# A change to a kernel

A Trainium2 kernel in raw Bass. Each change is traced through the code before it is run; then its result is given, and at the end why.

## The inputs

The reference program's inputs, by name, type and shape:

~~~text
L0_attn_x: float32 [8, 512, 512]
L0_attn_Wq: float32 [512, 2048]
L0_attn_Wk: float32 [512, 2048]
L0_attn_Wv: float32 [512, 2048]
L0_attn_Wg: float32 [512, 48]
L0_attn_Wo: float32 [2048, 512]
L0_ffn_W_r: float32 [512, 1]
L0_ffn_b_r: float32 [1]
L0_ffn_W1: float32 [512, 2048]
L0_ffn_b1: float32 [2048]
L0_ffn_W2: float32 [2048, 512]
L0_ffn_b2: float32 [512]
L0_ffn_position_ids: int32 [4, 1024]
L0_ffn_cache_position: int32 [1024]
~~~

## The kernel

This version passes the check below. Parts that the changes do not touch are left out, as marked.

~~~python
import numpy as np
import concourse.bass as bass
from concourse import mybir
from concourse.alu_op_type import AluOpType as ALU
B, N, D = 8, 512, 512
H, HD = 16, 128
BS = 64
NB = N // BS
WIN = 64
DFF = 4 * 512
KTOP = int(0.125 * 1024)
EPS = 1e-5
NEG = -1e30
P = 128
T = N // P
C = D // P
FT = DFF // P
EARLY = 4
# ... lines 19 to 27 left out
def consts():
    half = HD // 2
    inv = (np.float32(1.0) / np.float32(BASE) ** (np.arange(half, dtype=np.float32) / np.float32(half))).astype(np.float32)
    th = (np.arange(N, dtype=np.float32)[:, None] * inv[None, :]).astype(np.float32)
# ... lines 32 to 44 left out
    before = np.where(p[:, None] < p[None, :], 1.0, 0.0)
# ... lines 46 to 56 left out
class Region:
    def __init__(self, nc, at):
        self.nc, self.at = nc, at
    def __call__(self, name, shape, dt=F32):
        n = 4
        for s in shape[1:]:
            n *= s
        t = self.nc.alloc_sbuf_tensor_at(name, shape, dt, offset=self.at)
        self.at += -(-n // 32) * 32
        return t
def f32(ap):
    return ap.bitcast(F32)
def build(nc, x, wq, wk, wv, wg, wo, wr, br, w1, b1, w2, b2, rope_d, misc_d, late_d, out):
    keep = Region(nc, -(-nc.sbuf_base // 32) * 32)
    misc = keep("misc", [P, MISCW])
    gates = keep("gates", [P, H * B, 3, T])
    xt_at = keep.at
    xt_hi = keep("xt_hi", [P, B, C, N], F32R)
    xt_lo = keep("xt_lo", [P, B, C, N], F32R)
    phase = keep.at
    banks = [nc.alloc_psum_tensor(f"bank{i}", [P, 512], F32) for i in range(8)]
    o_dram = nc.dram_tensor("o_scratch", [H * B, P, N], F32, kind="Internal").ap()
# ... lines 79 to 81 left out
    qkv = Region(nc, phase)
    weights = Weights(nc, qkv, wq, wk, wv)
    phase = qkv.at
    normalise(nc, phase, banks, misc, m, gates, xt_hi, xt_lo, x, wg, misc_d, weights)
    chunks = Chunks(nc, Region(nc, xt_at), wo, o_dram)
    attend(nc, phase, banks, m, gates, xt_hi, xt_lo, weights, rope_d, o_dram, chunks)
    project_and_route(nc, xt_at, chunks, banks, m, late_d, x, wr, br, w1, b1, w2, b2, out)
class Weights:
    def __init__(self, nc, r, wq, wk, wv):
        self.nc = nc
        self.raw = [r(f"w_raw{k}", [P, C, HD]) for k in range(3)]
# ... lines 93 to 96 left out
        self.split = [nc.alloc_semaphore(f"w{k}_split") for k in range(3)]
    def load(self, sp, h):
        for k in range(3):
            if not isinstance(h, int):
                sp.wait_ge(self.split[k], h * 2)
            sp.dma_start(self.raw[k][:], self.dram[k][:, :, bass.ds(h * HD, HD)]).then_inc(self.loaded[k], 16)
    def high(self, act, h, k):
        act.wait_ge(self.loaded[k], h * 16 + 16)
        self.nc.scalar.activation(self.hi[k][:], self.raw[k][:], ACT.Copy).then_inc(self.split[k], 1)
    def low(self, eng, ops, h, k):
        eng.wait_ge(self.split[k], h * 2 + 1)
        ops.tensor_tensor(self.lo[k][:], self.raw[k][:], f32(self.hi[k][:]), ALU.subtract).then_inc(self.split[k], 1)
def normalise(nc, phase, banks, misc, m, gates, xt_hi, xt_lo, x, wg, misc_d, weights):
    r = Region(nc, phase)
    gates_v = gates[:].rearrange("p (h b) r t -> p h b r t", b=B)
    xin = r("xin", [P, 2, T, D])
    z = r("z", [P, T, D])
# ... lines 114 to 120 left out
    ge = r("ge", [P, N])
# ... lines 122 to 124 left out
    S = nc.alloc_semaphore
# ... lines 126 to 132 left out
    def steps(eng, body):
        body(0, 0, True, False, False)
        body(1, 1, True, True, False)
        with eng.Fori(1, B // 2) as pair:
            for s in range(2):
                body(pair * 2 + s, s, True, True, True)
        body(B, 0, False, True, True)
        body(B + 1, 1, False, False, True)
    with nc.Block() as block:
        @block.sync
        def _(sp):
# ... lines 144 to 151 left out
            weights.load(sp, 0)
# ... lines 153 to 158 left out
        def _(dve):
            def body(i, s, stat, split, gate):
# ... lines 161 to 170 left out
                if split:
# ... lines 172 to 205 left out
        def _(act):
            def body(i, s, stat, split, gate):
                if stat:
                    act.wait_ge(stat_step, i * NSTAT + 9)
                    nc.scalar.activation(sd[:], ve[:], ACT.Sqrt).then_inc(sd_ready, 1)
                if isinstance(i, int) and i == 0:
                    act.wait_ge(wg_loaded, 16)
                    nc.scalar.activation(wg_hi[:], wg_raw[:], ACT.Copy).then_inc(wg_split, 1)
                if split:
                    for c in range(C):
                        act.wait_ge(xt_transposed, (i - 1) * C + c + 1)
                        nc.scalar.activation(xt_hi[:, bass.ds(i - 1, 1), c, :], banks[c][:, :], ACT.Copy).then_inc(xt_hi_ready, 1)
                if gate:
                    act.wait_ge(g_projected, i - 1)
                    nc.scalar.activation(ge[:, :], banks[4][:, :], ACT.Sigmoid).then_inc(g_squashed, 1)
                if stat:
                    act.wait_ge(stat_step, i * NSTAT + NSTAT)
                    for t in range(T):
                        nc.scalar.activation(z[:, t], xin[:, s, t], ACT.Identity, bias=minus[:, t:t + 1],
                                             scale=y[:, t:t + 1]).then_inc(z_ready, 1)
            steps(act, body)
            for k in range(3):
                weights.high(act, 0, k)
        @block.tensor
        def _(pe):
            def body(i, s, stat, split, gate):
                if gate:
                    pe.wait_ge(g_squashed, i - 1)
                    if not stat:
                        pe.wait_ge(g_step, (i - 4) * NG + T)
                    for t in range(T):
                        last = nc.tensor.transpose(banks[5 + s][:, t * P:(t + 1) * P], ge[:, t * P:(t + 1) * P], m("ident"))
                    last.then_inc(g_transposed, 1)
                if stat:
                    pe.wait_ge(z_ready, i * T + T)
                    for c in range(C):
                        for t in range(T):
                            last = nc.tensor.transpose(banks[c][:, t * P:(t + 1) * P], z[:, t, c * P:(c + 1) * P], m("ident"))
                        last.then_inc(xt_transposed, 1)
                if split:
                    pe.wait_ge(xt_lo_ready, i * C)
                    for c in range(C):
                        for w, v in ((wg_hi, xt_hi), (wg_hi, xt_lo), (wg_lo, xt_hi)):
                            last = nc.tensor.matmul(banks[4][:, :], w[:, c, :], v[:, bass.ds(i - 1, 1), c, :],
                                                    start=(c == 0 and w is wg_hi and v is xt_hi), stop=(c == C - 1 and w is wg_lo))
                    last.then_inc(g_projected, 1)
# ... lines 252 to 254 left out
def attend(nc, phase, banks, m, gates, xt_hi, xt_lo, weights, rope_d, o_dram, chunks):
    r = Region(nc, phase)
    rope = r("rope", [P, 2, N])
    s_full = [r(f"s_full{k}", [P, N]) for k in range(2)]
    s_swap = [r(f"s_swap{k}", [P, N]) for k in range(2)]
    qk_hi = [r(f"qk_hi{k}", [P, N], F32R) for k in range(2)]
    qk_lo = [r(f"qk_lo{k}", [P, N], F32R) for k in range(2)]
    cosed = [r(f"cosed{k}", [P, N]) for k in range(2)]
    vt = r("vt", [P, N])
# ... lines 264 to 269 left out
    o_sb = r("o_sb", [P, N])
# ... lines 271 to 278 left out
    assert r.at <= nc.sbuf_usable_end, r.at
# ... lines 280 to 282 left out
    S = nc.alloc_semaphore
    rope_loaded = S("rope_loaded")
    w_hi, w_lo, w_split = weights.hi, weights.lo, weights.split
# ... lines 286 to 310 left out
    def steps(eng, body, start=lambda h: None, spare=lambda: None):
# ... lines 312 to 314 left out
        with eng.Fori(2, B - 1) as b:
            body(b, b, True, True, True, False)
        with eng.Fori(1, H) as h:
            body(h * B - 1, B - 1, True, True, True, h)
            start(h)
            with eng.Fori(0, B - 1) as b:
# ... lines 321 to 325 left out
    with nc.Block() as block:
        @block.sync
        def _(sp):
# ... lines 329 to 332 left out
            def body(u, b, project, score, end, split):
                if split is not False:
                    weights.load(sp, split)
                if project:
                    swap(u, 0)
                    swap(u, 1)
                if end:
                    sp.wait_ge(out_evacuated, u)
                    sp.dma_start(o_dram[bass.ds(u - 2, 1)].rearrange("o p n -> p (o n)"), o_sb[:]).then_inc(out_slot_free, 16)
            sp.dma_start(rope[:].rearrange("p a n -> p (a n)"), rope_d).then_inc(rope_loaded, 16)
            def load_chunks():
                sp.wait_ge(projected[2], H * B)
                chunks.load_first(sp, 0)
# ... lines 346 to 348 left out
        def _(pool):
# ... lines 350 to 361 left out
            def body(u, b, project, score, end, split):
                if project:
                    for k in range(2):
                        turn_cos(u, k)
                        if split is not False:
                            weights.low(pool, nc.gpsimd, split, k)
                    for part in (turn_sin, low):
                        for k in range(2):
                            part(u, k)
                    if split is not False:
                        weights.low(pool, nc.gpsimd, split, 2)
# ... lines 373 to 375 left out
            steps(pool, body, spare=lambda: chunks.low(pool, 0, 0, 1))
        @block.tensor
        def _(pe):
# ... lines 379 to 387 left out
            def body(u, b, project, score, end, split):
# ... lines 389 to 407 left out
                if end:
# ... lines 409 to 413 left out
                    for bank, js in ((6, (0,)), (7, (1,)), (4, (2, 3))):
                        at = 0
                        for j in js:
                            for t in range(j, T):
                                last = nc.tensor.transpose(banks[bank][:, at:at + P],
                                                           probs[:, E1OFF[t] + j * P:E1OFF[t] + (j + 1) * P], m("ident"))
                                at += P
# ... lines 421 to 432 left out
                if end:
                    n = 0
                    for j in range(T):
# ... lines 436 to 438 left out
                        w = N - PTQ0[j]
                        for v, p in ((v_hi, pt_hi), (v_hi, pt_lo), (v_lo, pt_hi)):
                            last = nc.tensor.matmul(banks[6][:, PTQ0[j]:N], v[:, j, :], p[:, PTOFF[j]:PTOFF[j] + w],
# ... lines 442 to 449 left out
        def _(act):
# ... lines 451 to 456 left out
            def split_weights(h, k):
                act.wait_ge(projected[k], h * B)
                weights.high(act, h, k)
            def high(u, k):
                act.wait_ge(roped[k], u + 1)
                if not (isinstance(u, int) and u == 0):
                    act.wait_ge(scores_ready, u * T)
                nc.scalar.activation(qk_hi[k][:], s_full[k][:], ACT.Copy).then_inc(hi_done[k], 1)
# ... lines 465 to 482 left out
            def body(u, b, project, score, end, split):
                for k in range(2):
                    if project:
                        evacuate(u, k)
                    if split is not False:
                        split_weights(split, k)
                if end:
                    for g in range(3):
                        pt_high(u, g)
                if score:
                    for t in (3, 2):
                        exp_of_row(u, t)
                        exp_of_window(u, t)
                if project:
                    high(u, 0)
                    if score:
                        act.wait_ge(v_transposed, u)
                    evacuate(u, 2)
                if score:
                    exp_of_row(u, 1)
                    exp_of_window(u, 1)
                if end:
                    act.wait_ge(out_ready, u - 1)
                    act.wait_ge(out_slot_free, (u - 2) * 16 + 16)
                    nc.scalar.activation(o_sb[:], banks[6][:, :], ACT.Copy).then_inc(out_evacuated, 1)
                if project:
                    high(u, 1)
                if score:
                    act.wait_ge(cmp_step, (u - 1) * NC + 3)
                    nc.scalar.activation(sc, sc, ACT.Exp).then_inc(exp_cmp, 1)
                    exp_of_row(u, 0)
                    exp_of_window(u, 0)
                    act.wait_ge(v_transposed, u)
                    nc.scalar.activation(v_hi[:].rearrange("p t d -> p (t d)"), banks[7][:, :], ACT.Copy).then_inc(v_hi_done, 1)
                if split is not False:
                    split_weights(split, 2)
            steps(act, body, spare=lambda: chunks.high_first(act, 0))
        @block.vector
        def _(dve):
# ... lines 522 to 541 left out
            def mix(t, part, to):
                b0, b1 = part
                nb = b1 - b0
                e = banks[t][:, b0 * BS:b1 * BS].rearrange("p (n s) -> p n s", s=BS)
                return nc.vector.scalar_tensor_tensor(out=to.rearrange("p (n s) -> p n s", s=BS), in0=e, scalar=coef[:, 1, t:t + 1],
                                                      in1=cb[:, t, b0:b1].rearrange("p (n o) -> p n o", o=1).to_broadcast([P, nb, BS]),
# ... lines 548 to 560 left out
            def body(u, b, project, score, end, split):
# ... lines 562 to 613 left out
            nc.vector.memset(f32(pt_lo[:, PTOFF[3]:PTOFF[3] + P]), 0.0).then_inc(zeros_set, 1)
            nc.vector.memset(sc, 0.0).then_inc(zeros_set, 1)
            nc.vector.tensor_copy(ident_h[:], m("ident")).then_inc(zeros_set, 1)
            nc.vector.tensor_copy(causal_h[:], m("causal")).then_inc(zeros_set, 1)
            dve.wait_ge(zeros_set, 5)
            steps(dve, body, spare=lambda: chunks.low_wo(dve, 0))
class Chunks:
    def __init__(self, nc, r, wo, o_dram):
        self.nc = nc
# ... lines 623 to 631 stand in the diff
        self.wo_v = wo.rearrange("(k g p) d -> k p g d", p=P, g=self.G)
        S = nc.alloc_semaphore
        self.raw_loaded = [S("raw_loaded0"), S("raw_loaded1")]
        self.hi_split, self.lo_split, self.chunk_used = S("hi_split"), S("lo_split"), S("chunk_used")
        self.wo_hi_split, self.wo_lo_split = S("wo_hi_split"), S("wo_lo_split")
    def load_first(self, sp, k):
        if k:
            sp.wait_ge(self.wo_lo_split, k)
        sp.dma_start(self.o_raw[0][:], self.wo_v[k]).then_inc(self.raw_loaded[0], 16)
        if k:
            sp.wait_ge(self.lo_split, k)
        sp.dma_start(self.o_raw[1][:], self.o_v[:, k * self.G:(k + 1) * self.G, 0, :]).then_inc(self.raw_loaded[1], 16)
    def high_first(self, act, k):
        act.wait_ge(self.raw_loaded[0], k * 16 + 16)
        self.nc.scalar.activation(self.wo_hi[:, k * self.G:(k + 1) * self.G, :], self.o_raw[0][:], ACT.Copy).then_inc(self.wo_hi_split, 1)
        act.wait_ge(self.raw_loaded[1], k * 16 + 16)
        if k >= 2:
            act.wait_ge(self.chunk_used, k + 1)
        self.nc.scalar.activation(self.o_hi[k % 2][:], self.o_raw[1][:], ACT.Copy).then_inc(self.hi_split, 1)
    def low_wo(self, dve, k):
        dve.wait_ge(self.wo_hi_split, k + 1)
        self.nc.vector.tensor_tensor(self.wo_lo[:, k * self.G:(k + 1) * self.G, :], self.o_raw[0][:],
                                     f32(self.wo_hi[:, k * self.G:(k + 1) * self.G, :]), ALU.subtract).then_inc(self.wo_lo_split, 1)
    def low(self, pool, b, k, slot):
        pool.wait_ge(self.hi_split, b * self.K + k + 1)
        self.nc.gpsimd.tensor_tensor(self.o_lo[k % 2][:], self.o_raw[slot][:], f32(self.o_hi[k % 2][:]),
                                     ALU.subtract).then_inc(self.lo_split, 1)
def project_and_route(nc, at, chunks, banks, m, late_d, x, wr, br, w1, b1, w2, b2, out):
    r = Region(nc, chunks.end)
    zsel_hi = r("zsel_hi", [P, C, B * P], F32R)
    zsel_lo = r("zsel_lo", [P, C, B * P], F32R)
    place = r("place", [P, B, N], F32R)
    weight = r("weight", [P, B, T])
    base_dram = nc.dram_tensor("base_scratch", [B, P, T, D], F32, kind="Internal").ap()
    G, K, wo_hi, wo_lo = chunks.G, chunks.K, chunks.wo_hi, chunks.wo_lo
    o_raw, o_hi, o_lo, o_v = chunks.o_raw, chunks.o_hi, chunks.o_lo, chunks.o_v
    raw_loaded, hi_split, lo_split, chunk_used = chunks.raw_loaded, chunks.hi_split, chunks.lo_split, chunks.chunk_used
    wo_lo_split = chunks.wo_lo_split
    xin = r("xin2", [P, T, D])
    x1 = r("x1", [P, T, D])
    z2 = r("z2", [P, T, D])
    wr_all = r("wr_all", [P, D])
    late = r("late", [P, 3 * P])
    before, slots, ones = (late[:, k * P:(k + 1) * P] for k in range(3))
    junk = r("junk", [P, D])
    diag = r("diag", [P, N])
# ... lines 678 to 681 left out
    wraw, wcol, count, sel, unsel, selcum, slot_sb = (r(k, [P, T]) for k in ("wraw", "wcol", "count", "sel", "unsel", "selcum", "slot_sb"))
    assert r.at <= nc.sbuf_usable_end, r.at
    S = nc.alloc_semaphore
    small_loaded = S("small_loaded")
    x_loaded, acc_ready, x1_ready = S("x2_loaded"), S("acc_ready"), S("x1_ready")
    step, sd_ready, z2_ready = S("route_step"), S("sd2_ready"), S("z2_ready")
    diag_ready, row_ready, sel_ready, slot_ready = S("diag_ready"), S("row_ready"), S("sel_ready"), S("slot_ready")
    onehot_ready, zsel_ready, place_ready = S("onehot_ready"), S("zsel_ready"), S("place_ready")
    zsel_hi_done, zsel_lo_done, place_done = S("zsel_hi_done"), S("zsel_lo_done"), S("place_done")
# ... lines 691 to 704 stand in the diff
            def load_o(b, k):
                sp.wait_ge(lo_split, b * K + k - 1)
                sp.dma_start(o_raw[k % 2][:], o_v[:, k * G:(k + 1) * G, bass.ds(b, 1), :].rearrange("p g o n -> p (g o) n"))\
                    .then_inc(raw_loaded[k % 2], 16)
            def load_x(b):
                sp.wait_ge(x1_ready, b * T + 1)
# ... lines 711 to 720 stand in the diff
                sp.wait_ge(base_ready, b * T + T)
                sp.dma_start(base_dram[bass.ds(b, 1)].rearrange("o p t d -> p (o t) d"), x1[:]).then_inc(base_stored, 16)
            for k in range(1, K):
                chunks.load_first(sp, k)
                if k == 1:
                    sp.dma_start(wr_all[:], wr.rearrange("d o -> o d").to_broadcast([P, D])).then_inc(small_loaded, 16)
                    sp.dma_start(late[:], late_d).then_inc(small_loaded, 16)
                    sp.dma_start(br_all[:], br.rearrange("(o d) -> o d", o=1).to_broadcast([P, 1])).then_inc(small_loaded, 16)
# ... lines 729 to 734 stand in the diff
        def _(act):
            def high(b, k):
                act.wait_ge(raw_loaded[k % 2], b * 32 + (k // 2) * 16 + 48)
                act.wait_ge(chunk_used, b * K + k + 1)
# ... lines 739 to 755 stand in the diff
                                     ACT.Copy).then_inc(zsel_hi_done, 1)
                act.wait_ge(place_ready, b + 1)
                nc.scalar.activation(place[:, bass.ds(b, 1), :], banks[7][:, :], ACT.Copy).then_inc(place_done, 1)
# ... lines 759 to 764 stand in the diff
        def _(pool):
            nc.gpsimd.memset(y[:], 0.0).then_inc(chunk_used, 1)
            nc.gpsimd.memset(yy[:], 0.0).then_inc(chunk_used, 1)
            nc.gpsimd.memset(sd[:], 0.0).then_inc(x1_ready, 1)
            nc.gpsimd.memset(ve[:], 0.0).then_inc(base_stored, 16)
            for k in range(1, K):
                chunks.low(pool, 0, k, 1)
            with pool.Fori(0, B - 1) as b:
                for k in range(K):
                    chunks.low(pool, b + 1, k, k % 2)
            first, rest = ex_gpsimd(pool)
            for f in range(EARLY):
                first(f)
# ... lines 778 to 788 stand in the diff
                    for g in range(G):
                        for o, w in ((o_hi, wo_hi), (o_hi, wo_lo), (o_lo, wo_hi)):
                            last = nc.tensor.matmul(banks[t][:, :], o[k % 2][:, g, t * P:(t + 1) * P], w[:, k * G + g, :],
                                                    start=(k == 0 and n == 0), stop=(k == K - 1 and n == 3 * G - 1))
# ... lines 793 to 818 stand in the diff
                        last = nc.tensor.matmul(banks[6][:, c * P:(c + 1) * P], z2[:, t, c * P:(c + 1) * P], onehot[:, t, :],
                                                start=(t == 0), stop=(t == T - 1))
                last.then_inc(zsel_ready, 1)
                for t in range(T):
# ... lines 823 to 831 stand in the diff
            batches(pe, body)
            rest()
        @block.vector
        def _(dve):
            v = nc.vector
            def body(b, more):
                at = [0]
                def after():
                    dve.wait_ge(step, b * NS + at[0])
                def did(ins):
                    ins.then_inc(step, 1)
                    at[0] += 1
                dve.wait_ge(x_loaded, b * 16 + 16)
                dve.wait_ge(base_stored, b * 16 + 16)
                for t in range(T):
                    if t < T - 1:
                        dve.wait_ge(acc_ready, b * (T - 1) + t + 1)
                    else:
                        dve.wait_ge(chunk_used, b * K + K + 2)
                    v.tensor_tensor(x1[:, t], xin[:, t], banks[t][:, :], ALU.add).then_inc(x1_ready, 1)
                for t in range(T):
                    dve.wait_ge(x1_ready, b * T + t + 2)
                    did(v.bn_stats(stats[:, t], x1[:, t]))
                after()
                v.memset(yy[:], 0.0)
                for t in range(T):
# ... lines 858 to 863 stand in the diff
                did(v.tensor_tensor(yy[:], y[:], y[:], ALU.mult))
                after()
                did(v.tensor_tensor(yy[:], yy[:], ve[:], ALU.mult))
                after()
                did(v.tensor_scalar(yy[:], yy[:], -0.5, 1.5, ALU.mult, ALU.add))
                after()
                did(v.tensor_tensor(y[:], yy[:], y[:], ALU.mult))
# ... lines 871 to 876 stand in the diff
                    after()
# ... lines 878 to 892 stand in the diff
                    did(v.tensor_scalar(junk[:], banks[4 if more else 6][:, :], wcol[:, t:t + 1], None, ALU.is_ge, ALU.add,
                                        accum_out=count[:, t:t + 1]))
                after()
                did(v.tensor_scalar(sel[:], count[:], float(KTOP), None, ALU.is_lt))
                after()
                did(v.tensor_copy(selcum[:, 1:2], sel[:, 0:1]))
                v.tensor_scalar(unsel[:], sel[:], -1.0, 1.0, ALU.mult, ALU.add).then_inc(step, 1)
                at[0] += 1
                after()
                did(v.tensor_tensor(selcum[:, 2:3], selcum[:, 1:2], sel[:, 1:2], ALU.add))
# ... lines 903 to 909 stand in the diff
                dve.wait_ge(slot_ready, b + 1)
                did(v.tensor_copy(slot_sb[:], banks[5 if more else 6][:, 0:T]))
                after()
# ... lines 913 to 920 stand in the diff
                assert at[0] == NS, (at[0], NS)
            v.memset(selcum[:], 0.0)
            for k in range(1, K):
                chunks.low_wo(dve, k)
# ... lines 925 to 947 stand in the diff
    bias_loaded = S("bias_loaded")
    w_loaded = [S("w12_loaded0"), S("w12_loaded1")]
    w1_hi_done, w1_lo_done, w2_hi_done, w2_lo_done = S("w1_hi_done"), S("w1_lo_done"), S("w2_hi_done"), S("w2_lo_done")
    hid_ready, gelu_done, hid_hi_done, hid_lo_done = S("hid_ready"), S("gelu_done"), S("hid_hi_done"), S("hid_lo_done")
    step_done, ffacc_ready, ff_ready = S("step_done"), S("ffacc_ready"), S("ff_ready")
    ff_hi_done, ff_lo_done = S("ff_hi_done"), S("ff_lo_done")
    spread_ready, final_ready = S("spread_ready"), S("final_ready")
    base_loaded = [S(f"base_loaded{s}") for s in range(NBASE)]
    stored = [S(f"stored{s}") for s in range(NBASE)]
    def spread_bank(n):
        return 6 + n % 2 if n < GB * T else 4 + n % T
    def early(f, body):
        body(f // 2, f % 2, f, f == 0, False)
    def tiles(eng, g, body):
        if g:
            for f in range(FT):
                body(g * FT // 2 + f // 2, f % 2, f, f == 0, f == FT - 1)
            return
        with eng.Fori(EARLY // 2, FT // 2 - 1) as pair:
            for s in range(2):
                body(pair, s, pair * 2 + s, False, False)
        for s in range(2):
            body(FT // 2 - 1, s, FT - 2 + s, False, s == 1)
    def sync(sp):
        def load(pair, s, f, first, last):
            if isinstance(pair, int) and pair % (FT // 2) == 0:
                return
            load_ahead(pair, s, f)
        def load_ahead(pair, s, f):
            if not (isinstance(pair, int) and pair == 0):
                sp.wait_ge(w1_lo_done, pair * 2 + s - 1)
                sp.wait_ge(w2_lo_done, pair * 2 + s - 1)
            sp.dma_start(w1_raw[s][:].rearrange("p (c f) -> p c f", c=C), w1_v[:, :, bass.ds(f * P, P)]).then_inc(w_loaded[s], 16)
            sp.dma_start(w2_raw[s][:], w2_v[bass.ds(f, 1)].rearrange("o p d -> p (o d)")).then_inc(w_loaded[s], 16)
        def load_base(n):
# ... lines 983 to 985 left out
            if t == 0:
                sp.wait_ge(base_stored, 16 * (b + 2))
            sp.dma_start(base[b % NBASE][:, t], base_dram[b, :, t]).then_inc(base_loaded[b % NBASE], 16)
        def store(n):
            b, t = divmod(n, T)
            sp.wait_ge(final_ready, n + 1)
            sp.dma_start(out[b, t * P:(t + 1) * P, :], base[b % NBASE][:, t]).then_inc(stored[b % NBASE], 16)
        def load_and_store(pair, s, f, first, last):
            load(pair, s, f, first, last)
            if f >= 3:
                store(f - 3)
            for n in [f + T] if f < FT // 2 else [2 * f - FT // 2 + T, 2 * f - FT // 2 + T + 1]:
                if n < (B - 2) * T:
# ... lines 999 to 1005 stand in the diff
                        sp.dma_start(b1_sb[:], b1).then_inc(bias_loaded, 16)
# ... lines 1007 to 1012 stand in the diff
            for n in range(T):
                load_base(n)
            tiles(sp, 1, load_and_store)
            for n in range((B - 2) * T, (B - 1) * T):
                load_base(n)
            for n in range(FT - 3, FT):
                store(n)
            for n in range((B - 1) * T, B * T):
                load_base(n)
            for n in range(FT, B * T):
# ... lines 1023 to 1026 left out
    def gpsimd(pool):
        def low(pair, s, f, first, last):
            for raw, hi, lo, hi_done, lo_done in ((w1_raw, w1_hi, w1_lo, w1_hi_done, w1_lo_done),
                                                  (w2_raw, w2_hi, w2_lo, w2_hi_done, w2_lo_done)):
                pool.wait_ge(hi_done, pair * 2 + s + 1)
                nc.gpsimd.tensor_tensor(lo[s][:], raw[s][:], f32(hi[s][:]), ALU.subtract).then_inc(lo_done, 1)
        def rest():
            for g in range(NG):
                tiles(pool, g, low)
        return lambda f: early(f, low), rest
    def scalar(act):
        def high(which, pair, s):
            raw, hi, done = ((w1_raw, w1_hi, w1_hi_done), (w2_raw, w2_hi, w2_hi_done))[which]
            act.wait_ge(w_loaded[s], pair * 32 + 32)
            if not (isinstance(pair, int) and pair == 0):
                act.wait_ge((hid_ready, step_done)[which], pair * 2 + s - 1)
            nc.scalar.activation(hi[s][:], raw[s][:], ACT.Copy).then_inc(done, 1)
        def body(pair, s, f, first, last):
            nxt = (pair + s, 1 - s)
            end = last and pair == B * P * FT // (GB * P) // 2 - 1
            if not end:
                high(0, *nxt)
            act.wait_ge(hid_ready, pair * 2 + s + 1)
            nc.scalar.activation(hid[s][:], banks[4 + s][:, :], ACT.Gelu_apprx_tanh, bias=b1_sb[:, bass.ds(f, 1)]).then_inc(gelu_done, 1)
            act.wait_ge(gelu_done, pair * 2 + s + 1)
            nc.scalar.activation(hid_hi[s][:], hid[s][:], ACT.Copy).then_inc(hid_hi_done, 1)
            if not end:
                high(1, *nxt)
        def split_rows(g):
            for q in range(GB):
                act.wait_ge(ff_ready, g * GB + q + 1)
                nc.scalar.activation(ff_hi[:, q], ff[:, q], ACT.Copy).then_inc(ff_hi_done, 1)
        def body_and_rows(pair, s, f, first, last):
            body(pair, s, f, first, last)
            if first:
# ... lines 1062 to 1070 stand in the diff
            tiles(act, 0, body)
            tiles(act, 1, body_and_rows)
            split_rows(1)
        return first, rest
    def tensor(pe):
        def hidden(g, pair, s):
            pe.wait_ge(w1_lo_done, pair * 2 + s + 1)
            k = 0
            for c in range(C):
                for w, z in ((w1_hi, zsel_hi), (w1_hi, zsel_lo), (w1_lo, zsel_hi)):
                    last = nc.tensor.matmul(banks[4 + s][:, :], w[s][:, c * P:(c + 1) * P], z[:, c, g * GB * P:(g + 1) * GB * P],
# ... lines 1082 to 1084 left out
        def spread(b, t):
            n = b * T + t
            pe.wait_ge(ff_lo_done, b + 1)
            if n >= 2:
                pe.wait_ge(final_ready, n - (T - 1) if n >= GB * T + T else min(n - 1, GB * T))
            for k, v in enumerate((ff_hi, ff_lo)):
                last = nc.tensor.matmul(banks[spread_bank(n)][:, :], place[:, b, t * P:(t + 1) * P], v[:, b % GB],
                                        start=(k == 0), stop=(k == 1))
            last.then_inc(spread_ready, 1)
        def step(g, pair, s, f, first, last):
            if not last:
                hidden(g, pair + s, 1 - s)
            elif g + 1 < NG:
                pe.wait_ge(zsel_lo_done, B)
                pe.wait_ge(place_done, B)
                hidden(g + 1, pair + s, 1 - s)
            if g:
                for n in range(f - 1 if f else 0, f + 1 if last else f):
                    spread((g - 1) * GB + n // T, n % T)
                if first:
                    pe.wait_ge(ff_ready, g * GB)
            pe.wait_ge(w2_lo_done, pair * 2 + s + 1)
            pe.wait_ge(hid_lo_done, pair * 2 + s + 1)
            for q in range(GB):
                for k, (h, w) in enumerate(((hid_hi, w2_hi), (hid_hi, w2_lo), (hid_lo, w2_hi))):
                    ins = nc.tensor.matmul(banks[q][:, :], h[s][:, q * P:(q + 1) * P], w[s][:],
                                           start=(first and k == 0), stop=(last and k == 2))
                if last and q < GB - 1:
                    ins.then_inc(ffacc_ready, 1)
            ins.then_inc(step_done, 1)
        def first(f):
            if f == 0:
                pe.wait_ge(zsel_lo_done, GB)
                hidden(0, 0, 0)
            early(f, lambda *at: step(0, *at))
        def rest():
            tiles(pe, 0, lambda *at: step(0, *at))
            tiles(pe, 1, lambda *at: step(1, *at))
            for b in range(GB, B):
# ... lines 1124 to 1126 left out
    def vector(dve):
        def low(pair, s, f, first, last):
            dve.wait_ge(hid_hi_done, pair * 2 + s + 1)
            nc.vector.tensor_tensor(hid_lo[s][:], hid[s][:], f32(hid_hi[s][:]), ALU.subtract).then_inc(hid_lo_done, 1)
        def rows(g):
            for q in range(GB):
                if q < GB - 1:
                    dve.wait_ge(ffacc_ready, g * (GB - 1) + q + 1)
                else:
                    dve.wait_ge(step_done, (g + 1) * FT)
                nc.vector.tensor_tensor(ff[:, q], banks[q][:, :], b2_all[:], ALU.add).then_inc(ff_ready, 1)
        def low_rows(g, q):
            dve.wait_ge(ff_hi_done, g * GB + q + 1)
            nc.vector.tensor_tensor(ff_lo[:, q], ff[:, q], f32(ff_hi[:, q]), ALU.subtract).then_inc(ff_lo_done, 1)
        def final(b, t):
# ... lines 1142 to 1145 left out
            nc.vector.scalar_tensor_tensor(out=base[b % NBASE][:, t], in0=banks[spread_bank(n)][:, :], scalar=weight[:, b, t:t + 1],
                                           in1=base[b % NBASE][:, t], op0=ALU.mult, op1=ALU.add).then_inc(final_ready, 1)
        def low_and_final(pair, s, f, first, last):
            low(pair, s, f, first, last)
            if first:
                for q in range(GB):
# ... lines 1152 to 1154 left out
        def rest():
            dve.wait_ge(bias_loaded, 32)
            tiles(dve, 0, low)
            rows(0)
            tiles(dve, 1, low_and_final)
            rows(1)
            low_rows(1, 0)
            for q in range(GB):
                if q + 1 < GB:
                    low_rows(1, q + 1)
                for t in range(T):
                    final(GB + q, t)
# ... lines 1167 to 1170 left out
def given(inputs):
    a = {n: np.ascontiguousarray(inputs[n]) for n in _INS}
    a["L0_ffn_b1"] = np.ascontiguousarray(a["L0_ffn_b1"].reshape(FT, P).T)
    a["rope"], a["misc"], a["late"] = consts()
    return a
def kernel(**inputs):
# ... lines 1177 to 1183 left out
    out = nc.dram_tensor("out", (B, N, D), F32, kind="ExternalOutput").ap()
# ... lines 1185 to 1187 left out
~~~

## The check

Each version is built for the chip and then run in the instruction-level simulator with its race detector on. The run must end, and the outputs must be finite and agree with the reference within bounds. A version can fail by a data race, a semaphore race, a deadlock, NaN or inf, wrong values, a read of memory that it has not written, or a refusal by the build. The simulator fills memory that was never written with NaN and refuses most reads of bytes that still belong to an earlier tile.

## Change 1, to the kernel above

~~~diff
--- before.py
+++ after.py
@@ -623,9 +623,14 @@
         self.G = 4
         self.K = H // self.G
         self.wo_hi, self.wo_lo = r("wo_hi", [P, H, D], F32R), r("wo_lo", [P, H, D], F32R)
-        self.o_raw = [r(f"o_raw{s}", [P, self.G, N]) for s in range(2)]
+        self.raw_at, self.split_at = [0, 0], [0, 0]
+        self.o_raw = [None, None]
+        for s in range(2):
+            self.raw_at[s] = r.at
+            self.o_raw[s] = r(f"o_raw{s}", [P, self.G, N])
         self.o_hi, self.o_lo = [None, None], [None, None]
         for s in range(2):
+            self.split_at[s] = r.at
             self.o_hi[s], self.o_lo[s] = r(f"o_hi{s}", [P, self.G, N], F32R), r(f"o_lo{s}", [P, self.G, N], F32R)
         self.end = r.at
         self.o_v = o_dram.rearrange("(h b) p n -> p h b n", b=B)
@@ -691,14 +696,20 @@
     base_ready, base_stored = S("base_ready"), S("base_stored")
     NS = 4 + 4 + 1 + 5 + T + 1 + 1 + T + 1 + 3 + 1
     def batches(eng, body):
-        with eng.Fori(0, B - 1) as b:
+        with eng.Fori(0, B - 2) as b:
             body(b, True)
+        body(B - 2, "next")
         body(B - 1, False)
     def wait_used(eng):
         eng.wait_ge(chunk_used, B * K + 2)
+    def wait_raw_free(eng):
+        eng.wait_ge(lo_split, B * K - 1)
+    def wait_split_free(eng):
+        eng.wait_ge(chunk_used, B * K + 1)
     ex_sync, ex_gpsimd, ex_scalar, ex_tensor, ex_vector = experts(
-        nc, at, banks, zsel_hi, zsel_lo, place, weight, base_dram, (wait_used, zsel_lo_done, place_done, base_stored),
-        w1, b1, w2, b2, out)
+        nc, at, chunks, r, banks, zsel_hi, zsel_lo, place, weight, base_dram,
+        (wait_used, wait_raw_free, wait_split_free, zsel_lo_done, place_done, base_stored), w1, b1, w2, b2, out)
+    assert r.at <= nc.sbuf_usable_end, r.at
     with nc.Block() as block:
         @block.sync
         def _(sp):
@@ -711,10 +722,12 @@
                 sp.dma_start(xin[:], x[bass.ds(b, 1)].rearrange("o (t p) d -> p (o t) d", p=P)).then_inc(x_loaded, 16)
             def body(b, more):
                 if more:
-                    for k in range(K):
+                    for k in range(1, K):
                         load_o(b + 1, k)
                         if k == 1:
                             load_x(b + 1)
+                    if more != "next":
+                        load_o(b + 2, 0)
                 else:
                     for f in range(EARLY):
                         first(f)
@@ -729,6 +742,7 @@
             sp.wait_ge(wo_lo_split, K)
             load_x(0)
             first, rest = ex_sync(sp)
+            load_o(1, 0)
             batches(sp, body)
             rest()
         @block.scalar
@@ -739,17 +753,20 @@
                 nc.scalar.activation(o_hi[k % 2][:], o_raw[k % 2][:], ACT.Copy).then_inc(hi_split, 1)
             def body(b, more):
                 if more:
-                    high(b + 1, 0)
                     high(b + 1, 1)
                 else:
-                    first(-1)
+                    first(0)
                 act.wait_ge(step, b * NS + 9)
                 nc.scalar.activation(sd[:], ve[:], ACT.Sqrt).then_inc(sd_ready, 1)
                 if more:
                     high(b + 1, 2)
                     high(b + 1, 3)
+                    if more == "next":
+                        first(-1)
+                    else:
+                        high(b + 2, 0)
                 else:
-                    for f in range(EARLY):
+                    for f in range(1, EARLY):
                         first(f)
                 act.wait_ge(zsel_ready, b + 1)
                 nc.scalar.activation(zsel_hi[:, :, bass.ds(b * P, P)], banks[6][:, :].rearrange("p (c s) -> p c s", c=C),
@@ -759,6 +776,7 @@
             for k in range(1, K):
                 chunks.high_first(act, k)
             first, rest = ex_scalar(act)
+            high(1, 0)
             batches(act, body)
             rest()
         @block.gpsimd
@@ -778,11 +796,12 @@
             rest()
         @block.tensor
         def _(pe):
-            def chunk(b, k, first=False):
-                pe.wait_ge(lo_split, b * K + k + 1)
+            def chunk(b, k, first=False, rows=range(T)):
+                if rows[0] == 0:
+                    pe.wait_ge(lo_split, b * K + k + 1)
                 if first:
                     pe.wait_ge(wo_lo_split, k + 1)
-                for t in range(T):
+                for t in rows:
                     if k == 0 and not first:
                         pe.wait_ge(x1_ready, b * T + (t - 2))
                     n = 0
@@ -793,26 +812,29 @@
                             n += 1
                     if k == K - 1 and t < T - 1:
                         last.then_inc(acc_ready, 1)
-                last.then_inc(chunk_used, 1)
+                if rows[-1] == T - 1:
+                    last.then_inc(chunk_used, 1)
             def body(b, more):
                 if more:
                     chunk(b + 1, 0)
+                    chunk(b + 1, 1)
                 else:
                     pe.wait_ge(x1_ready, B * T + 1)
                     first(0)
+                    first(1)
                 pe.wait_ge(diag_ready, b * T + T)
                 nc.tensor.matmul(banks[4 if more else 6][:, :], ones, diag[:], start=True, stop=True).then_inc(row_ready, 1)
                 if more:
-                    chunk(b + 1, 1)
+                    chunk(b + 1, 2)
                 else:
-                    first(1)
+                    first(2)
                 pe.wait_ge(sel_ready, b + 1)
                 nc.tensor.matmul(banks[5 if more else 6][:, 0:T], before, sel[:], start=True, stop=False)
                 nc.tensor.matmul(banks[5 if more else 6][:, 0:T], ones, selcum[:], start=False, stop=True).then_inc(slot_ready, 1)
                 if more:
-                    chunk(b + 1, 2)
+                    chunk(b + 1, 3, rows=range(0, T // 2))
                 else:
-                    first(2)
+                    first(3)
                 pe.wait_ge(onehot_ready, b * T + T)
                 for c in range(C):
                     for t in range(T):
@@ -823,9 +845,7 @@
                     last = nc.tensor.transpose(banks[7][:, t * P:(t + 1) * P], onehot[:, t, :], m("ident"))
                 last.then_inc(place_ready, 1)
                 if more:
-                    chunk(b + 1, 3)
-                else:
-                    first(3)
+                    chunk(b + 1, 3, rows=range(T // 2, T))
             for k in range(K):
                 chunk(0, k, first=True)
             first, rest = ex_tensor(pe)
@@ -858,6 +878,8 @@
                     did(v.bn_aggr(mv[:, t], stats[:, t]))
                 after()
                 did(v.tensor_scalar(ve[:], mv[:, :, 1], EPS, None, ALU.add))
+                if not more:
+                    first(0)
                 dve.wait_ge(sd_ready, b + 1)
                 did(v.reciprocal(y[:], sd[:]))
                 after()
@@ -871,6 +893,8 @@
                 after()
                 for t in range(T):
                     v.tensor_scalar(z2[:, t], x1[:, t], mv[:, t, 0:1], y[:, t:t + 1], ALU.subtract, ALU.mult).then_inc(z2_ready, 1)
+                if not more:
+                    first(1)
                 dve.wait_ge(small_loaded, 48)
                 for t in range(T):
                     dve.wait_ge(z2_ready, b * T + t + 1)
@@ -878,15 +902,13 @@
                     did(v.tensor_tensor_reduce(out=junk[:], in0=z2[:, t], in1=wr_all[:], scale=1.0, scalar=0.0,
                                                op0=ALU.mult, op1=ALU.add, accum_out=wraw[:, t:t + 1]))
                 after()
-                if not more:
-                    first(0)
                 did(v.tensor_scalar(wcol[:], wraw[:], br_all[:, 0:1], None, ALU.add))
                 did(v.tensor_scalar(weight[:, bass.ds(b, 1), :], wraw[:].rearrange("p (o t) -> p o t", o=1), br_all[:, 0:1], None, ALU.add))
                 after()
                 for t in range(T):
                     v.tensor_scalar(diag[:, t * P:(t + 1) * P], m("ident"), wcol[:, t:t + 1], None, ALU.mult).then_inc(diag_ready, 1)
                 if not more:
-                    first(1)
+                    first(2)
                 dve.wait_ge(row_ready, b + 1)
                 for t in range(T):
                     after()
@@ -903,7 +925,7 @@
                 after()
                 v.tensor_tensor(selcum[:, 3:4], selcum[:, 2:3], sel[:, 2:3], ALU.add).then_inc(sel_ready, 1)
                 if not more:
-                    first(2)
+                    first(3)
                 for t in range(T):
                     v.scalar_tensor_tensor(out=x1[:, t], in0=z2[:, t], scalar=unsel[:, t:t + 1], in1=x1[:, t],
                                            op0=ALU.mult, op1=ALU.add).then_inc(base_ready, 1)
@@ -913,8 +935,6 @@
                 for t in range(T):
                     v.tensor_scalar(onehot[:, t], slots, slot_sb[:, t:t + 1], sel[:, t:t + 1],
                                     ALU.is_equal, ALU.mult).then_inc(onehot_ready, 1)
-                if not more:
-                    first(3)
                 dve.wait_ge(zsel_hi_done, b + 1)
                 v.tensor_tensor(zsel_lo[:, :, bass.ds(b * P, P)], banks[6][:, :].rearrange("p (c s) -> p c s", c=C),
                                 f32(zsel_hi[:, :, bass.ds(b * P, P)]), ALU.subtract).then_inc(zsel_lo_done, 1)
@@ -925,23 +945,25 @@
             first, rest = ex_vector(dve)
             batches(dve, body)
             rest()
-def experts(nc, at, banks, zsel_hi, zsel_lo, place, weight, base_dram, routed, w1, b1, w2, b2, out):
-    wait_used, zsel_lo_done, place_done, base_stored = routed
+def experts(nc, at, chunks, tail, banks, zsel_hi, zsel_lo, place, weight, base_dram, routed, w1, b1, w2, b2, out):
+    wait_used, wait_raw_free, wait_split_free, zsel_lo_done, place_done, base_stored = routed
     r = Region(nc, at)
+    raw, split, apart = Region(nc, chunks.raw_at[0]), Region(nc, chunks.split_at[0]), Region(nc, chunks.raw_at[1])
     GB = 4
     NG = B // GB
-    w1_raw, w2_raw = ([r(f"{n}{s}", [P, 512]) for s in range(2)] for n in ("w1_raw", "w2_raw"))
-    w1_hi, w1_lo, w2_hi, w2_lo = ([r(f"{n}{s}", [P, 512], F32R) for s in range(2)] for n in ("w1_hi", "w1_lo", "w2_hi", "w2_lo"))
-    b1_sb = r("b1_sb", [P, FT])
-    b2_all = r("b2_all", [P, D])
+    w1_raw, w2_raw = ([raw(f"{n}{s}", [P, 512]) for s in range(2)] for n in ("w1_raw", "w2_raw"))
+    w1_hi, w1_lo, w2_hi, w2_lo = ([split(f"{n}{s}", [P, 512], F32R) for s in range(2)] for n in ("w1_hi", "w1_lo", "w2_hi", "w2_lo"))
+    assert raw.at <= chunks.raw_at[1] and split.at <= chunks.split_at[1]
+    b1_sb = tail("b1_sb", [P, FT])
+    b2_all = tail("b2_all", [P, D])
     hid = [r(f"hid{s}", [P, GB * P]) for s in range(2)]
     hid_hi = [r(f"hid_hi{s}", [P, GB * P], F32R) for s in range(2)]
-    hid_lo = [r(f"hid_lo{s}", [P, GB * P], F32R) for s in range(2)]
+    hid_lo = [apart(f"hid_lo{s}", [P, GB * P], F32R) for s in range(2)]
     ff = r("ff", [P, GB, D])
     ff_hi, ff_lo = r("ff_hi", [P, GB, D], F32R), r("ff_lo", [P, GB, D], F32R)
     NBASE = 4
     base = [r(f"base{s}", [P, T, D]) for s in range(NBASE)]
-    assert r.at <= nc.sbuf_usable_end, r.at
+    assert r.at <= chunks.raw_at[0] and apart.at <= chunks.split_at[0]
     w1_v = w1.rearrange("(c p) f -> p c f", p=P)
     w2_v = w2.rearrange("(f p) d -> f p d", p=P)
     S = nc.alloc_semaphore
@@ -999,7 +1021,7 @@
                     load_base(n)
         def first(f):
             if f == 0:
-                wait_used(sp)
+                wait_raw_free(sp)
                 for s in range(2):
                     load_ahead(0, s, s)
                     if s == 0:
@@ -1007,6 +1029,7 @@
                         sp.dma_start(b2_all[:], b2.rearrange("(o d) -> o d", o=1).to_broadcast([P, D])).then_inc(bias_loaded, 16)
             early(f, load)
         def rest():
+            wait_used(sp)
             tiles(sp, 0, load)
             for s in range(2):
                 load_ahead(FT // 2, s, s)
@@ -1062,9 +1085,10 @@
                 split_rows(0)
         def first(f):
             if f < 0:
-                act.wait_ge(bias_loaded, 32)
+                wait_split_free(act)
                 high(0, 0, 0)
                 high(1, 0, 0)
+                act.wait_ge(bias_loaded, 32)
             else:
                 early(f, body)
         def rest():
~~~

### Trace

1. Hunks in order.
   - `Chunks`: records `raw_at`, `split_at`; the layout is unchanged.
   - `batches`: `Fori(0, 6)`, then `body(6, "next")`, `body(7, False)`; new `wait_raw_free` (`lo_split` 31) and `wait_split_free` (`chunk_used` 33); `experts` gets `chunks` and the tail region.
   - SP: `load_o(1, 0)` up front; each body loads k = 1..3 and then (b+2, 0).
   - ACT: `high(1, 0)` up front; `high(b+2, 0)` late in the body; `first(-1)` moves to body 6, and `first(0)` goes ahead of the Sqrt.
   - PE: chunks move one place earlier; chunk 3 is split in rows 0-1 and 2-3 around the banks 6 and 7 work; `first(1..3)` move one place earlier.
   - DVE: `first(0..3)` each move earlier.
   - `experts`: weight tiles over `o_raw[0]`, `o_hi[0]`, `o_lo[0]`; `hid_lo` over `o_raw[1]`; biases in the tail; waits changed in `first` and `rest`.

2. Layout. `wo_hi` and `wo_lo` take 32768 B each, so `raw_at[0]` is 65536 past `xt_at`. The `r` tiles are hid 4096, hid_hi 4096, ff 8192, ff_hi and ff_lo 16384, base 32768: 65536 in all, so the assert holds with equality. `raw` holds 4 × 2048 = 8192, exactly `o_raw[0]`. `split` holds 8 × 2048 = 16384, exactly `o_hi[0]` and `o_lo[0]`. `apart` holds 4096 of 8192. The tail grows by 64 + 2048 B. MISCW, `sbuf_base` and some tiles are left out, so the full total cannot be formed.

3. SP loads. `load_o(1, 0)` follows `sp.wait_ge(wo_lo_split, K)`, so the last `wo` chunk in `o_raw[0]` has been read. Its own wait is `lo_split` >= 3. `raw_loaded[0]` stands at 64 after batch 0, and `high(1, 0)` waits 32 + 48 = 80, met by this load. For b = 3, `load_o(5, 0)` waits `lo_split` >= 19, which is low(4, 2), the last reader of slot 0. Body 6 loads only (7, 1..3). No load runs over a live slot.

4. ACT highs. `chunk_used` starts with 2 from the Pool memsets. `high(b+2, 0)` waits (b+2)·4 + 1, which is chunk (b+1, 2) complete. PE runs that chunk after the row matmul, and the DVE's `diag` needs only `sd_ready`, which ACT has already given. `high(b+1, 3)` needs chunk (b+1, 1), now ahead of the `diag_ready` wait. Chunk (b+1, 1) needs `high(b+1, 1)`, ahead of the Sqrt. No cycle appears, and the Pool's `low` order matches the order of the highs.

5. Does splitting chunk 3 break accumulation? Rows 0-1 end in banks 0 and 1, rows 2-3 in banks 2 and 3; the work between writes banks 6 and 7. `chunk_used` rises only where `rows[-1] == T - 1`, and `acc_ready` still rises for t = 0, 1, 2 in order. The second half inherits the first half's `lo_split` wait on the same queue. This closes.

6. Reuse of slot 0. SP's `wait_raw_free` is `lo_split` >= 31, low(7, 2), which followed ACT's read of the same raw. ACT's `wait_split_free` is `chunk_used` >= 33 = 2 + 31, chunk (7, 2), the last reader of `o_hi[0]`/`o_lo[0]`. The Pool's `w1_lo` write follows `w1_hi_done` from ACT, so it inherits that order. `hid_lo` over `o_raw[1]` is written by the DVE after `chunk_used` >= 34. `hid` and `hid_hi` cover `wo_hi` heads 0-3, last read by chunk (7, 0). `base` loads follow the `wait_used(sp)` now in `rest`. All are ordered.

7. Can `first(-1)` in body 6 stall? It waits `w_loaded[0]` >= 32, loaded by SP in body 7, after SP's `base_ready` >= 28. The DVE gives that in body 6 after `sel`, with no need of ACT beyond `sd_ready` 7. ACT then continues to `zsel_hi`. It closes.

8. The early tiles in body 7.
   - f = 0: ACT runs `high(0, 0, 1)`, gelu and `hid_hi`, needing `hid_ready` 1 from PE after `x1_ready` 33. The DVE's `first(0)` comes after the ninth step increment, so ACT's `step` wait is met and the Sqrt follows.
   - f = 1: nxt = (1, 0), so `w_loaded[0]` >= 64. SP loads f = 2 in its own `first(2)`, after `w1_lo_done` 1. `step_done` 1 needs `hid_lo_done` 1, which the DVE gave. The DVE's `first(1)` after `z2` is met.
   - f = 2: nxt = (1, 1), so `w_loaded[1]` >= 64, from SP's `first(3)`. `high(1, 1, 1)` needs `step_done` 2, so `hid_lo_done` 2, given before `diag`. It is met.

9. f = 3: pair = 1, s = 1, so `nxt = (pair + s, 1 - s)` = (2, 0). `last` is False, so `end` is False and `high(0, 2, 0)` runs first. It waits `act.wait_ge(w_loaded[s], pair * 32 + 32)`, that is `w_loaded[0]` >= 96. Who gives the third 32? SP's `first(0)` loads f = 0 and 1, `first(2)` and `first(3)` load f = 2 and 3. Slot 0 has therefore had only f = 0 and f = 2: 64. The f = 4 load is in `tiles(sp, 0, load)` inside `rest`.

10. What stands before SP's `rest`? Body 7 ends with `sp.wait_ge(base_ready, b * T + T)`, that is 32. Batches 0..6 give 28; the last four come from the DVE's `x1` updates in body 7, `.then_inc(base_ready, 1)`. In the changed DVE body, `first(3)` stands directly before that loop. Its `low` waits `dve.wait_ge(hid_hi_done, pair * 2 + s + 1)` = 4. The fourth `hid_hi_done` is ACT's, issued after `high(0, 2, 0)`.

11. The ring: DVE waits `hid_hi_done` 4; ACT waits `w_loaded[0]` 96; SP waits `base_ready` 32; the DVE gives 32 only after its own wait. Could another increment break it? `base_ready` is raised only in that loop in the printed lines, and the weight loads come only from SP. Before the change, only `first(2)` stood ahead of the base loop and `first(3)` came after `onehot`, so SP could proceed. The ring does not depend on timing.

12. Remaining places. PE's `first(3)` ahead of `onehot_ready` needs `hid_lo_done` 4 and so hangs behind the same ring. `bias_loaded` still reaches 32 before the first gelu and before `rows(0)`.

13. Weighing. The slot reuse, bank reuse and chunk counts close. The tail's 2112 B leave a small chance of a refusal over space that cannot be settled. The certain fault is the ring of steps 9 to 11 in the last batch, met on every schedule. The forecast is a hang.

Verdict before the run: it deadlocks (chance of passing: 3 in 100).

### Result

The version deadlocked.

~~~text
DeadlockException: Deadlock detected!
simulate(): machine quiescent with 42 timeline(s) still parked — deadlock:
  core 0 I-3136: parked on SemWait { wait: SyncWait { sync_type: semaphore, id: 185, ant_name: Some("base_ready"), wait_mode: sem_ge_imm, wait_value: Some(32), wait_reg: None }, receive_overhead_ns: 0 }
  core 0 I-3497: parked on SemWait { wait: SyncWait { sync_type: semaphore, id: 188, ant_name: Some("w12_loaded0"), wait_mode: sem_ge_imm, wait_value: Some(96), wait_reg: None }, receive_overhead_ns: 4 }
  core 0 I-3820: parked on SemWait { wait: SyncWait { sync_type: semaphore, id: 190, ant_name: Some("w1_hi_done"), wait_mode: sem_ge_reg, wait_value: None, wait_reg: Some("Pool_tmp_3817") }, receive_overhead_ns: 35 }
  core 0 I-4686: parked on SemWait { wait: SyncWait { sync_type: semaphore, id: 191, ant_name: Some("w1_lo_done"), wait_mode: sem_ge_imm, wait_value: Some(5), wait_reg: None }, receive_overhead_ns: 29 }
[cut]
~~~

## Trying a fix

Steps 9 to 11 already found this ring. The printed waits fit it: `base_ready` 32 is SP's, `w12_loaded0` 96 is ACT's, `w1_hi_done` is the Pool's, and `w1_lo_done` 5 is PE's in `first(3)`. The DVE's wait is not among the printed lines; the message is cut. A repair must put the DVE's base updates ahead of `first(3)`.

~~~diff
--- before.py
+++ after.py
@@ -925,9 +925,9 @@
                 after()
                 v.tensor_tensor(selcum[:, 3:4], selcum[:, 2:3], sel[:, 2:3], ALU.add).then_inc(sel_ready, 1)
-                if not more:
-                    first(3)
                 for t in range(T):
                     v.scalar_tensor_tensor(out=x1[:, t], in0=z2[:, t], scalar=unsel[:, t:t + 1], in1=x1[:, t],
                                            op0=ALU.mult, op1=ALU.add).then_inc(base_ready, 1)
+                if not more:
+                    first(3)
                 dve.wait_ge(slot_ready, b + 1)
                 did(v.tensor_copy(slot_sb[:], banks[5 if more else 6][:, 0:T]))
~~~

The DVE now raises `base_ready` to 32 before its fourth hidden tile. SP stores, passes `wait_used` (34, reached in body 6) and loads f = 4, as `w1_lo_done` 3 and `w2_lo_done` 3 need only `step_done` 1. ACT gets 96 and gives `hid_hi_done` 4; PE gets `w1_lo_done` 5. No count or byte changes. The remaining risk is a race over the reused slots that the hang hid, though steps 2 to 6 recount cleanly. Chance of passing: 87 in 100.

The patched version passed the check.

The run confirms that the ring is gone and that no race showed behind it; the patched version was not run on a chip. The patch cures the fault, giving up `first(3)` ahead of the base updates. "A repair must" is false: by the printed waits, loading f = 4 before SP's `base_ready` wait would also break the ring. "need only `step_done` 1" omits `w_loaded[0]` 64. "recount cleanly" overlooks `small_loaded` in step 4.

## Why change 1 failed

The rule comes from the code: semaphore waits that close a cycle cannot be met in any order of events when no increment from outside the cycle can meet one of them. The Trainium skill's page on debugging hangs lists unsatisfiable waits as a cause, so a chip would hang too (not run). Before the change, the DVE's base updates preceded its `first(3)`, so SP could reach its load for f = 4 without the fourth hidden tile.

The trace in hindsight. The forecast was right. Steps 9 to 11 decided it; their counts of loads and base updates recount correctly.
- Step 11's "only `first(2)` stood ahead of the base loop" is false: `first(0)` and `first(1)` did too.
- Step 4's "`diag` needs only `sd_ready`" is false: `small_loaded` 48 is also waited for, among others.
- Step 1's "each body loads k = 1..3 and then (b+2, 0)" fails for bodies 6 and 7; step 3 corrects body 6.
- Step 12's `hid_lo_done` 4 is needed, but PE's printed wait, `w1_lo_done` 5, comes before it, in `hidden(0, 2, 0)`.

Step 13's doubt about space is settled: the version built and ran, and the patched version changes no allocation.

To carry over. When an engine's steps are moved ahead of the work that releases the loader's next wait, count how many loads the loader issues before that wait against the highest load the moved steps need, the look-ahead of the engines they wait on included.
